# A change to a kernel

A Trainium2 kernel in Tile for eight cores. Each change is traced through the code before it is run; then its result is given, and at the end why.

## The inputs

From the reference program:

~~~python
kernel_name = 'mk_flamingo_gated_d1_seqx_r2_9602ef'
~~~

The reference program's inputs, by name, type and shape, before any split over the cores:

~~~text
x: bfloat16 [4, 1024, 1024]
ctx_1024: bfloat16 [4, 1024, 512]
g_xattn: bfloat16 [1]
g_ffn: bfloat16 [1]
L0_xattn_Wq: bfloat16 [128, 512]
L0_xattn_bq: bfloat16 [128]
L0_xattn_Wk: bfloat16 [128, 512]
L0_xattn_bk: bfloat16 [128]
L0_ffn_W: bfloat16 [1024, 1024]
L0_ffn_b: bfloat16 [1024]
L0_ffn_lora_A: bfloat16 [8, 16, 1024]
L0_ffn_lora_B: bfloat16 [8, 1024, 16]
L0_ffn_gate_w: bfloat16 [8, 1024]
L0_ffn_gate_b: bfloat16 [8]
~~~

## The kernel

This version passes the check below.

~~~python
import concourse.bass as bass
import concourse.tile as tile
from concourse import mybir
from concourse.libnrt import (
    PhysicalAddress,
    get_dma_mask_from_physical,
    logical_to_physical_core_id,
)
from concourse.masks import make_identity
BF = mybir.dt.bfloat16
F32 = mybir.dt.float32
F32R = mybir.dt.float32r
ALU = mybir.AluOpType
ACTF = mybir.ActivationFunctionType
AX = mybir.AxisListType
POOL = mybir.EngineType.Pool
def input_shard_spec():
    bat = ("core_a", "core_b")
    all8 = ("core_a", "core_b", "hbm")
    return {
        "x": (bat, "hbm", None),
        "ctx_1024": (bat, "hbm", None),
        "L0_ffn_W": (all8, None),
        "L0_ffn_lora_A": (all8, None, None),
        "L0_ffn_lora_B": (None, all8, None),
        "L0_ffn_gate_w": (all8, None),
    }
def _bcast(ap, n):
    return ap.rearrange("(o d) -> o d", o=1).to_broadcast([128, n])
def kernel(tc, ins, outs):
    nc = tc.nc
    out = outs[0]
    x, ctx = ins["x"], ins["ctx_1024"]
    FW = 146
    PB = 8 * FW
    PAY = PB + 128
    pieces = [(lt, 512 * j, 512) for lt in range(3) for j in range(2)]
    pieces += [(3, 256 * j, 256) for j in range(4)]
    NP = len(pieces)
    with (
        tc.sbuf_pool(name="const", bufs=1) as cp,
        tc.sbuf_pool(name="work", bufs=2) as wp,
        tc.sbuf_pool(name="small", bufs=4) as sp,
        tc.psum_pool(name="pst", bufs=2) as pst,
    ):
        KT_own = cp.tile([128, 512], F32R, name="KT_own")
        KT_sib = cp.tile([128, 512], F32R, name="KT_sib")
        PT_own = [cp.tile([128, 2, 8, 128], BF, name=f"PT_own{i}") for i in range(2)]
        PT_sib = [cp.tile([128, 2, 8, 128], BF, name=f"PT_sib{i}") for i in range(2)]
        pay = cp.tile([128, PAY], BF, name="pay")
        WT = cp.tile([128, 8, PAY], BF, name="WT")
        ots = [cp.tile([128, pieces[i][2]], BF, name=f"ot{i}") for i in range(NP)]
        recv = [cp.tile([128, 7, pieces[i][2]], BF, name=f"recv{i}") for i in range(NP)]
        nc.scalar.preload_act_table_set("natural_log_exp_and_others")
        ctx_sb = cp.tile([128, 4, 512], BF, name="ctx_sb")
        ctx_v = ctx.rearrange("b (t p) c -> p (b t) c", p=128)
        wqk = cp.tile([128, 2, 512], BF, name="wqk")
        bqk = cp.tile([128, 2], BF, name="bqk")
        gts = cp.tile([128, 2], BF, name="gts")
        x_sb = cp.tile([128, 4, 2, 512], BF, name="x_sb")
        W_sb = cp.tile([128, 1024], BF, name="W_sb")
        ag = cp.tile([17, 1024], BF, name="ag")
        lb = cp.tile([128, 8, 16], BF, name="lb")
        b_sb = cp.tile([128, 1024], BF, name="b_sb")
        gb_sb = cp.tile([128, 8], BF, name="gb_sb")
        ident = cp.tile([128, 128], BF, name="ident")
        warm = cp.tile([128, 512], BF, name="warm")
        eps = cp.tile([128, 1], F32, name="eps")
        iota8 = cp.tile([128, 8], F32, name="iota8")
        bg = cp.tile([128, 1024], F32, name="bg")
        x1 = [cp.tile([128, 1024], F32, name=f"x1_{i}") for i in range(4)]
        wT = cp.tile([128, 2, 4, 128], BF, name="wT")
        cT = cp.tile([128, 2, 4, 256], BF, name="cT")
        QT = cp.tile([128, 512], F32R, name="QT")
        bqf = cp.tile([128, 2], F32, name="bqf")
        th = cp.tile([128, 2], F32, name="th")
        ng1 = cp.tile([128, 1], F32, name="ng1")
        xT = cp.tile([128, 4, 8, 128], BF, name="xT")
        pay_f = pay[:, 0:PB].rearrange("p (q f) -> p q f", q=8)
        nc.scalar.dma_start(wqk[:, 0], ins["L0_xattn_Wk"][:, :])
        for i in range(2):
            nc.sync.dma_start(ctx_sb[:, 2 * i : 2 * i + 2], ctx_v[:, 2 * i : 2 * i + 2])
        nc.scalar.dma_start(wqk[:, 1], ins["L0_xattn_Wq"][:, :])
        make_identity(nc, ident[:])
        with nc.allow_non_contiguous_dma("bias columns"):
            nc.gpsimd.dma_start(bqk[:, 0:1], ins["L0_xattn_bk"].rearrange("(d o) -> d o", o=1))
            nc.gpsimd.dma_start(bqk[:, 1:2], ins["L0_xattn_bq"].rearrange("(d o) -> d o", o=1))
        nc.gpsimd.dma_start(gts[:, 0:1], _bcast(ins["g_xattn"], 1))
        nc.gpsimd.dma_start(gts[:, 1:2], _bcast(ins["g_ffn"], 1))
        nc.sync.dma_start(W_sb[:], ins["L0_ffn_W"][:, :])
        pid_sp = nc.sync.partition_id()
        h_sp = pid_sp % 2
        x_v = x.rearrange("b (t p) c -> p (b t) c", p=128)
        def load_x(eng, h, u):
            for j in range(2):
                off = h * 512 if j == 0 else 512 - h * 512
                eng.dma_start(x_sb[:, 2 * u : 2 * u + 2, j, :], x_v[:, 2 * u : 2 * u + 2, bass.ds(off, 512)])
        load_x(nc.sync, h_sp, 0)
        nc.sync.dma_start(lb[:], ins["L0_ffn_lora_B"].rearrange("e o r -> o e r"))
        nc.sync.dma_start(ag[0:16], ins["L0_ffn_lora_A"].rearrange("e r d -> (e r) d"))
        nc.sync.dma_start(ag[16:17], ins["L0_ffn_gate_w"][:, :])
        nc.vector.memset(warm[:], 0.0)
        nc.vector.memset(eps[:], 1e-5)
        nc.vector.memset(pay_f[:, :, 145:146], 0.0)
        order = {mybir.EngineType.PE, mybir.EngineType.Activation, mybir.EngineType.DVE, POOL, mybir.EngineType.SP}
        with (
            tc.collective(
                replica_groups=[list(range(8))],
                shared_outs=[KT_sib[:], WT[:]] + [t[:] for t in PT_sib] + [t[:] for t in recv],
                sems=5 + NP,
            ) as cc,
            tc.manual_schedule(engines=order),
        ):
            s_w, s_k, s_p0, s_p1, s_l = cc.sems[:5]
            s_out = cc.sems[5:]
            def route(arm, t):
                me = arm.logical % 8
                ph = logical_to_physical_core_id(
                    arm.logical - me + t, arm.node_id_4, trn_type="TRN2"
                )
                pa = PhysicalAddress.from_phys(ph, node_id=arm.node_id_4)
                return pa, get_dma_mask_from_physical(arm.pa.phys, ph)
            def send_sib(dst, src, sem):
                counts = set()
                for arm in tc.SwitchCoreId([POOL]):
                    pa, mask = route(arm, (arm.logical % 8) ^ 1)
                    cc.remote_dma(
                        dst, src, remote_sem=sem, pid=pa.pnc, routing_id=pa.rid, dma_engine_mask=mask
                    )
                    counts.add(mask.bit_count())
                (n,) = counts
                return n
            def send_out(i, src):
                for arm in tc.SwitchCoreId([POOL]):
                    me = arm.logical % 8
                    if me == 0:
                        total = 0
                        for r in range(1, 8):
                            ph = logical_to_physical_core_id(
                                arm.logical + r, arm.node_id_4, trn_type="TRN2"
                            )
                            total += get_dma_mask_from_physical(ph, arm.pa.phys).bit_count()
                        cc.wait_inc(s_out[i], total, acquire=[recv[i][:]])
                    else:
                        pa, mask = route(arm, 0)
                        cc.remote_dma(
                            recv[i][:, me - 1],
                            src,
                            remote_sem=s_out[i],
                            pid=pa.pnc,
                            routing_id=pa.rid,
                            dma_engine_mask=mask,
                            local_sem=s_l,
                        )
                        if i == NP - 1:
                            cc.wait_inc(
                                s_l,
                                NP * mask.bit_count(),
                                acquire_for_writing=[t[:] for t in ots],
                                block_collective=True,
                            )
            h_dve = nc.vector.partition_id() % 2
            h_act = nc.scalar.partition_id() % 2
            def w_t(j, eng):
                pw = pst.tile([128, 4, 128], BF, name="tp")
                for c in range(4):
                    nc.tensor.transpose(pw[:, c], wqk[:, j, c * 128 : (c + 1) * 128], ident[:])
                if eng == 0:
                    nc.vector.tensor_copy(wT[:, j], pw[:])
                else:
                    nc.scalar.copy(wT[:, j], pw[:])
            def c_t(g):
                for h in range(2):
                    pc = pss.tile([128, 2, 2, 128], BF, name="ct")
                    for t in range(2):
                        for c in range(2):
                            cc_ = (2 * h + c) * 128
                            nc.tensor.transpose(pc[:, c, t], ctx_sb[:, 2 * g + t, cc_ : cc_ + 128], ident[:])
                    nc.vector.tensor_copy(cT[:, g, 2 * h : 2 * h + 2], pc[:].rearrange("p c t n -> p c (t n)"))
            def proj(pk, j, src, dst, g, eng):
                for c in range(4):
                    nc.tensor.matmul(pk[:], wT[:, j, c], src(c), start=(c == 0), stop=(c == 3))
                d = dst[:, g * 256 : (g + 1) * 256]
                if eng == 0:
                    nc.vector.tensor_scalar(
                        out=d, in0=pk[:], scalar1=bqf[:, j : j + 1], scalar2=None, op0=ALU.add
                    )
                else:
                    nc.scalar.activation(d, pk[:], ACTF.Identity, bias=bqf[:, j : j + 1], scale=1.0)
            def proj_k(g):
                pk = psm.tile([128, 256], F32, name="mm")
                proj(pk, 0, lambda c: cT[:, g, c], KT_own, g, 1 - g)
            def proj_q(g):
                pk = pst.tile([128, 256], F32, name="tp")
                proj(pk, 1, lambda c: cT[:, g, c], QT, g, g)
            with (
                tc.psum_pool(name="psk", bufs=2, reuse_waits="tile") as psm,
                tc.psum_pool(name="pss", bufs=4, reuse_waits="tile") as pss,
            ):
                wps = psm.tile([128, 512], F32, name="mm")
                for i in range(5):
                    nc.tensor.matmul(wps[:], warm[:, 0:128], warm[:], start=True, stop=True)
                c_t(0)
                w_t(0, 0)
                c_t(1)
                nc.vector.tensor_copy(bqf[:], bqk[:])
                proj_k(0)
                proj_k(1)
                w_t(1, 1)
                n_p = send_sib(KT_sib[:], KT_own[:], s_k)
                proj_q(0)
                proj_q(1)
                nc.scalar.activation(th[:], gts[:], ACTF.Exp, scale=2.0)
                nc.vector.tensor_scalar_add(th[:], th[:], 1.0)
                nc.vector.reciprocal(th[:], th[:])
                nc.vector.tensor_scalar(out=th[:], in0=th[:], scalar1=-2.0, scalar2=1.0, op0=ALU.mult, op1=ALU.add)
                nc.vector.tensor_scalar(out=ng1[:], in0=th[:, 0:1], scalar1=-1.0, scalar2=None, op0=ALU.mult)
                load_x(nc.scalar, h_act, 1)
                cc.wait_inc(s_k, n_p, acquire=[KT_sib[:]])
                nc.gpsimd.dma_start(b_sb[:], _bcast(ins["L0_ffn_b"], 1024))
                nc.gpsimd.dma_start(gb_sb[:], _bcast(ins["L0_ffn_gate_b"], 8))
            def x_t(j, u):
                pt = pst.tile([128, 2, 4, 128], BF, name="tp")
                for t in range(2):
                    for k in range(4):
                        nc.tensor.transpose(
                            pt[:, t, k], x_sb[:, 2 * u + t, j, k * 128 : (k + 1) * 128], ident[:]
                        )
                return pt
            def x_e(j, u, pt, eng):
                dst = xT[:, 2 * u : 2 * u + 2, 4 * j : 4 * j + 4]
                if eng == 0:
                    nc.vector.tensor_copy(dst, pt)
                else:
                    nc.scalar.copy(dst, pt)
            def pay_w():
                pwt = pst.tile([128, 8, 128], BF, name="tp")
                for q in range(8):
                    nc.tensor.transpose(pwt[:, q], W_sb[:, q * 128 : (q + 1) * 128], ident[:])
                return pwt
            def pay_t():
                pt = pst.tile([128, 272], BF, name="tp")
                pag = pt[:, 0:144].rearrange("p (q f) -> p q f", q=8)
                for q in range(8):
                    nc.tensor.transpose(pag[:, q, 0:17], ag[:, q * 128 : (q + 1) * 128], ident[0:17, 0:17])
                nc.tensor.transpose(pt[:, 144:272], lb[:].rearrange("p e r -> p (e r)"), ident[:])
                return pag, pt[:, 144:272]
            def pay_evac(pwt, pag, plb):
                nc.scalar.activation(pay_f[:, :, 0:128], pwt[:], ACTF.Copy, scale=th[:, 1:2])
                nc.scalar.copy(pay_f[:, :, 128:145], pag[:, :, 0:17])
                nc.scalar.activation(pay[:, PB:PAY], plb, ACTF.Copy, scale=th[:, 1:2])
            def pay_send():
                return cc.remote_dma_broadcast_einops(
                    WT[:], pay[:], remote_sem=s_w, repeat="R p f -> S p R f"
                )
            def xm_mm(lt, j, pm, gs=(0, 1)):
                PT = (PT_own, PT_sib)[j]
                for g in gs:
                    for k in range(8):
                        nc.tensor.matmul(
                            pm[:, g * 256 : (g + 1) * 256].rearrange("p (a b) -> p a b", a=2),
                            xT[:, lt, k],
                            PT[g][:, :, (k + 4 * j) % 8],
                            start=(k == 0),
                            stop=(k == 7),
                        )
            xmv, xrs = {}, {}
            def x_mean_act(lt):
                mv = sp.tile([128, 2], F32, name="mva")
                scr = wp.tile([128, 1024], BF, name="x1n")
                nc.scalar.activation(
                    scr[:], x_sb[:, lt].rearrange("p a b -> p (a b)"), ACTF.Copy, scale=-1.0 / 1024,
                    accum_out=mv[:, 1:2],
                )
                xmv[lt] = mv
            def x_var_act(lt):
                mv = xmv[lt]
                ss = sp.tile([128, 1], F32, name="ss")
                scr = wp.tile([128, 1024], BF, name="x1n")
                nc.scalar.activation(
                    scr[:], x_sb[:, lt].rearrange("p a b -> p (a b)"), ACTF.Square, bias=mv[:, 1:2],
                    scale=1.0, accum_out=ss[:],
                )
                rs = sp.tile([128, 1], F32, name="rsa")
                nc.scalar.activation(rs[:], ss[:], ACTF.Ln, bias=eps[:], scale=1.0 / 1024)
                nc.scalar.activation(rs[:], rs[:], ACTF.Exp, scale=-0.5)
                nc.scalar.activation(mv[:, 0:1], mv[:, 1:2], ACTF.Copy, scale=-1.0)
                xrs[lt] = rs
            with tc.psum_pool(name="psb", bufs=3, reuse_waits="tile") as psb:
                pes, nms, Ps, sms, pts = {}, {}, {}, {}, {}
                def e_own(qt):
                    pes[qt] = psb.tile([128, 2, 512], F32, name="big")
                    q0 = QT[:, qt * 128 : (qt + 1) * 128]
                    nc.tensor.matmul(pes[qt][:, 0], q0, KT_own[:], start=True, stop=True)
                def e_sib(qt):
                    q0 = QT[:, qt * 128 : (qt + 1) * 128]
                    nc.tensor.matmul(pes[qt][:, 1], q0, KT_sib[:], start=True, stop=True)
                def mx_own(qt):
                    nms[qt] = sp.tile([128, 2], F32, name="nm")
                    nc.vector.tensor_reduce(
                        out=nms[qt][:, 0:1], in_=pes[qt][:, 0], axis=AX.X, op=ALU.max, negate=True
                    )
                def mx_sib(qt):
                    nc.vector.tensor_reduce(
                        out=nms[qt][:, 1:2], in_=pes[qt][:, 1], axis=AX.X, op=ALU.max, negate=True
                    )
                    nc.vector.tensor_tensor(
                        out=nms[qt][:, 0:1], in0=nms[qt][:, 0:1], in1=nms[qt][:, 1:2], op=ALU.min
                    )
                def mx_all(qt):
                    nms[qt] = sp.tile([128, 2], F32, name="nm")
                    nc.vector.tensor_reduce(
                        out=nms[qt][:, 0:1], in_=pes[qt][:], axis=AX.XY, op=ALU.max, negate=True
                    )
                def exp(qt):
                    P = wp.tile([128, 1024], BF, name="P")
                    sm = sp.tile([128, 1], F32, name="sm")
                    nc.scalar.activation(
                        P[:], pes[qt][:].rearrange("p a b -> p (a b)"), ACTF.Exp, bias=nms[qt][:, 0:1], scale=1.0,
                        accum_out=sm[:],
                    )
                    Ps[qt], sms[qt] = P, sm
                def nrm(qt):
                    sc = sp.tile([128, 1], F32, name="sc")
                    nc.vector.reciprocal(sc[:], sms[qt][:])
                    nc.vector.tensor_scalar(
                        out=Ps[qt][:], in0=Ps[qt][:], scalar1=sc[:], scalar2=th[:, 0:1], op0=ALU.mult, op1=ALU.mult
                    )
                def p_t(qt):
                    pt = pst.tile([128, 8, 128], BF, name="tp")
                    for k in range(8):
                        nc.tensor.transpose(pt[:, k], Ps[qt][:, k * 128 : (k + 1) * 128], ident[:])
                    pts[qt] = pt
                def p_e(qt, eng):
                    dst = PT_own[qt // 2][:, qt % 2]
                    if eng == 0:
                        nc.vector.tensor_copy(dst, pts[qt][:])
                    else:
                        nc.scalar.copy(dst, pts[qt][:])
                e_own(0)
                e_own(1)
                mx_own(0)
                mx_own(1)
                e_own(2)
                x0 = x_t(0, 0)
                x_e(0, 0, x0[:], 1)
                pwt = pay_w()
                plds = pay_t()
                e_sib(0)
                e_sib(1)
                e_sib(2)
                mx_sib(0)
                mx_own(2)
                mx_sib(1)
                pay_evac(pwt, *plds)
                x0 = x_t(1, 0)
                exp(0)
                mx_sib(2)
                exp(1)
                nrm(0)
                p_t(0)
                e_own(3)
                e_sib(3)
                x_e(1, 0, x0[:], 0)
                exp(2)
                nrm(1)
                p_t(1)
                mx_all(3)
                p_e(0, 0)
                xu = psb.tile([128, 2, 2, 4, 128], BF, name="big")
                for j in range(2):
                    for t in range(2):
                        for k in range(4):
                            nc.tensor.transpose(
                                xu[:, j, t, k], x_sb[:, 2 + t, j, k * 128 : (k + 1) * 128], ident[:]
                            )
                exp(3)
                p_e(1, 0)
                send_sib(PT_sib[0][:], PT_own[0][:], s_p0)
                nrm(2)
                p_t(2)
                p_e(2, 1)
                nrm(3)
                p_t(3)
                p_e(3, 0)
                send_sib(PT_sib[1][:], PT_own[1][:], s_p1)
                n_w = pay_send()
                x_mean_act(0)
                x_var_act(0)
                x_e(0, 1, xu[:, 0], 1)
                x_e(1, 1, xu[:, 1], 1)
            nc.gpsimd.iota(
                iota8[:], [[1, 8]], base=0, channel_multiplier=0, allow_small_or_imprecise_dtypes=True
            )
            nc.gpsimd.tensor_scalar(
                out=bg[:], in0=b_sb[:], scalar1=th[:, 1:2], scalar2=0.0, op0=ALU.mult, op1=ALU.add
            )
            cc.wait_inc(s_p0, n_p, acquire=[PT_sib[0][:]])
            cc.wait_inc(s_p1, n_p, acquire=[PT_sib[1][:]])
            cc.wait_inc(s_w, n_w, acquire=[WT[:]])
            def stats(src, tag):
                st = sp.tile([128, 2, 6], F32, name="st" + tag)
                for j in range(2):
                    nc.vector.bn_stats(st[:, j], src[:, 512 * j : 512 * j + 512])
                mv = sp.tile([128, 2], F32, name="mv" + tag)
                nc.vector.bn_aggr(mv[:], st[:].rearrange("p a b -> p (a b)"))
                rs = sp.tile([128, 1], F32, name="rs" + tag)
                nc.scalar.activation(rs[:], mv[:, 1:2], ACTF.Ln, bias=eps[:], scale=1.0)
                nc.scalar.activation(rs[:], rs[:], ACTF.Exp, scale=-0.5)
                return mv, rs
            xnb, st1, x1bs, X1Ts, xgTs = {}, {}, {}, {}, {}
            def x_stats(lt):
                xmv[lt], xrs[lt] = stats(x_sb[:, lt].rearrange("p a b -> p (a b)"), "x")
            def xm_ev(lt, j, pm):
                cols = bass.ds(h_dve * 512 if j == 0 else 512 - h_dve * 512, 512)
                nc.vector.scalar_tensor_tensor(
                    out=x1[lt][:, cols], in0=pm[:], scalar=xrs[lt][:], in1=x_sb[:, lt, j], op0=ALU.mult, op1=ALU.add
                )
                if j == 0:
                    st1[lt] = sp.tile([128, 2, 6], F32, name="st1")
                nc.vector.bn_stats(st1[lt][:, j], x1[lt][:, cols])
            def xm(lt, j):
                pm = psm.tile([128, 512], F32, name="mm")
                xm_mm(lt, j, pm)
                xm_ev(lt, j, pm)
            def ln(lt):
                mv = sp.tile([128, 2], F32, name="mv1")
                nc.vector.bn_aggr(mv[:], st1[lt][:].rearrange("p a b -> p (a b)"))
                rs = sp.tile([128, 1], F32, name="rs1")
                nc.scalar.activation(rs[:], mv[:, 1:2], ACTF.Ln, bias=eps[:], scale=1.0)
                nc.scalar.activation(rs[:], rs[:], ACTF.Exp, scale=-0.5)
                nm = sp.tile([128, 1], F32, name="nm1")
                nc.vector.tensor_scalar(out=nm[:], in0=mv[:, 0:1], scalar1=-1.0, scalar2=None, op0=ALU.mult)
                nc.scalar.activation(nm[:], nm[:], ACTF.Copy, scale=rs[:])
                nb = sp.tile([128, 1], F32, name="nb")
                nc.vector.tensor_scalar(
                    out=nb[:], in0=xmv[lt][:, 0:1], scalar1=xrs[lt][:], scalar2=ng1[:], op0=ALU.mult, op1=ALU.mult
                )
                xnb[lt] = nb
                x1n = wp.tile([128, 1024], BF, name="x1n")
                x1b = cp.tile([128, 1024], F32, name=f"x1b{lt}")
                st1[lt] = (x1n,)
                x1bs[lt] = x1b
                nc.scalar.activation(x1n[:, 0:512], x1[lt][:, 0:512], ACTF.Identity, bias=nm[:], scale=rs[:])
                nc.vector.tensor_scalar(
                    out=x1n[:, 512:1024], in0=x1[lt][:, 512:1024],
                    scalar1=mv[:, 0:1], scalar2=rs[:], op0=ALU.subtract, op1=ALU.mult,
                )
            def addb(lt):
                nc.gpsimd.tensor_tensor(out=x1bs[lt][:], in0=x1[lt][:], in1=bg[:], op=ALU.add)
            def x1_t(lt):
                pt = pst.tile([128, 8, 128], BF, name="tp")
                for k in range(8):
                    nc.tensor.transpose(pt[:, k], st1[lt][0][:, k * 128 : (k + 1) * 128], ident[:])
                X1T = wp.tile([128, 8, 128], BF, name="X1T")
                nc.scalar.copy(X1T[:], pt[:])
                X1Ts[lt] = X1T
            def xa(lt):
                pxa = pso.tile([128, 8, 17], F32, name="pxa", bufs=1)
                for k in range(8):
                    nc.tensor.matmul(
                        pxa[:], X1Ts[lt][:, k], WT[:, :, k * FW + 128 : k * FW + 145], start=(k == 0), stop=(k == 7)
                    )
                lg = sp.tile([128, 8], F32, name="lg")
                nc.vector.tensor_tensor(out=lg[:], in0=pxa[:, :, 16], in1=gb_sb[:], op=ALU.add)
                m8 = sp.tile([128, 8], F32, name="m8")
                i8 = sp.tile([128, 8], mybir.dt.uint32, name="i8")
                nc.vector.max_with_indices(m8[:], i8[:], lg[:])
                i2 = sp.tile([128, 2], F32, name="i2")
                nc.vector.tensor_copy(i2[:], i8[:, 0:2])
                e = sp.tile([128, 1], F32, name="e")
                nc.scalar.activation(e[:], m8[:, 0:1], ACTF.Exp, bias=m8[:, 1:2], scale=-1.0)
                gb = sp.tile([128, 8], F32, name="gb")
                nc.vector.tensor_scalar(
                    out=gb[:], in0=iota8[:], scalar1=i2[:, 1:2], scalar2=e[:], op0=ALU.is_equal, op1=ALU.mult
                )
                ga = sp.tile([128, 8], F32, name="ga")
                nc.vector.scalar_tensor_tensor(
                    out=ga[:], in0=iota8[:], scalar=i2[:, 0:1], in1=gb[:], op0=ALU.is_equal, op1=ALU.add
                )
                den = sp.tile([128, 1], F32, name="den")
                nc.vector.tensor_scalar_add(den[:], e[:], 1.0)
                nc.vector.reciprocal(den[:], den[:])
                xg = sp.tile([128, 8, 16], BF, name="xg")
                nc.vector.scalar_tensor_tensor(
                    out=xg[:], in0=pxa[:, :, 0:16], scalar=den[:],
                    in1=ga[:].unsqueeze(2).to_broadcast([128, 8, 16]), op0=ALU.mult, op1=ALU.mult,
                )
                xgTs[lt] = xg
            def xg_t(lt):
                pg = pst.tile([128, 128], BF, name="tp")
                nc.tensor.transpose(pg[:], xgTs[lt][:].rearrange("p e r -> p (e r)"), ident[:])
                xgT = sp.tile([128, 128], BF, name="xgT")
                nc.vector.tensor_copy(xgT[:], pg[:])
                xgTs[lt] = xgT
            pos = {}
            def w_mm(i, ks=range(8)):
                lt, c0, cw = pieces[i]
                r0, nr = c0 // 128, cw // 128
                if ks[0] == 0:
                    po = pso.tile([128, 512], F32, name="po")
                    pos[i] = (po, po[:, 0:cw].rearrange("p (a b) -> p a b", a=nr))
                for k in ks:
                    nc.tensor.matmul(
                        pos[i][1], X1Ts[lt][:, k], WT[:, r0 : r0 + nr, k * FW : k * FW + 128],
                        start=(k == 0), stop=False,
                    )
            def w_out(i, ev=True):
                lt, c0, cw = pieces[i]
                r0, nr = c0 // 128, cw // 128
                nc.tensor.matmul(pos[i][1], xgTs[lt][:], WT[:, r0 : r0 + nr, PB:PAY], start=False, stop=True)
                if ev:
                    w_ev(i)
            def w_ev(i):
                lt, c0, cw = pieces[i]
                ot = ots[i]
                nc.vector.scalar_tensor_tensor(
                    out=ot[:], in0=pos[i][0][:, 0:cw], scalar=xnb[lt][:], in1=x1bs[lt][:, c0 : c0 + cw],
                    op0=ALU.add, op1=ALU.add,
                )
                send_out(i, ot[:])
                ov = out.rearrange("b (h t p) c -> t p (b h) c", h=2, p=128)[lt]
                cols = slice(c0, c0 + cw)
                nc.sync.dma_start(ov[:, 0, cols], ot[:], cond=(pid_sp == 0))
                nc.sync.dma_start(ov[:, 1:8, cols], recv[i][:], cond=(pid_sp == 0))
            with (
                tc.psum_pool(name="psm", bufs=2, reuse_waits="tile") as psm,
                tc.psum_pool(name="pso", bufs=3, reuse_waits="tile") as pso,
            ):
                x_stats(1)
                xm(0, 0)
                x_mean_act(2)
                x_var_act(2)
                xm(1, 0)
                xm(0, 1)
                ln(0)
                addb(0)
                x_mean_act(3)
                x_var_act(3)
                xm(2, 0)
                xm(1, 1)
                x1_t(0)
                ln(1)
                addb(1)
                pm3 = psm.tile([128, 512], F32, name="mm")
                xm_mm(3, 0, pm3)
                xa(0)
                w_mm(0)
                x1_t(1)
                w_mm(1, range(0, 1))
                xg_t(0)
                w_mm(1, range(1, 3))
                xm_ev(3, 0, pm3)
                w_out(0)
                xm(2, 1)
                ln(2)
                addb(2)
                w_mm(1, range(3, 8))
                w_out(1)
                xa(1)
                w_mm(2)
                x1_t(2)
                w_mm(3, range(0, 1))
                xg_t(1)
                w_mm(3, range(1, 3))
                w_out(2)
                xm(3, 1)
                ln(3)
                addb(3)
                w_mm(3, range(3, 8))
                w_out(3)
                xa(2)
                w_mm(4)
                x1_t(3)
                w_mm(5, range(0, 1))
                xg_t(2)
                w_mm(5, range(1, 3))
                w_out(4)
                w_mm(5, range(3, 8))
                w_out(5)
                xa(3)
                w_mm(6)
                w_mm(7)
                w_mm(8, range(0, 2))
                xg_t(3)
                w_mm(8, range(2, 5))
                w_out(6)
                w_out(7)
                w_mm(8, range(5, 8))
                w_out(8)
                w_mm(9)
                w_out(9)
~~~

## The check

Each version is built for the chip and then run in the instruction-level simulator with its race detector on. The run must end, and the outputs must be finite and agree with the reference within bounds. A version can fail by a data race, a semaphore race, a deadlock, NaN or inf, wrong values, a read of memory that it has not written, or a refusal by the build. The simulator fills memory that was never written with NaN and refuses most reads of bytes that still belong to an earlier tile. Tile gives a tile its slot at its first write; tiles of one tag take their slots in the order in which the code first writes them, while other ready work may be reordered; a deadlock over slots is found when the kernel is built.

## Change 1, to the kernel above

~~~diff
--- before.py
+++ after.py
@@ -84,9 +84,10 @@
         make_identity(nc, ident[:])
         with nc.allow_non_contiguous_dma("bias columns"):
             nc.gpsimd.dma_start(bqk[:, 0:1], ins["L0_xattn_bk"].rearrange("(d o) -> d o", o=1))
-            nc.gpsimd.dma_start(bqk[:, 1:2], ins["L0_xattn_bq"].rearrange("(d o) -> d o", o=1))
         nc.gpsimd.dma_start(gts[:, 0:1], _bcast(ins["g_xattn"], 1))
         nc.gpsimd.dma_start(gts[:, 1:2], _bcast(ins["g_ffn"], 1))
+        with nc.allow_non_contiguous_dma("bias columns"):
+            nc.gpsimd.dma_start(bqk[:, 1:2], ins["L0_xattn_bq"].rearrange("(d o) -> d o", o=1))
         nc.sync.dma_start(W_sb[:], ins["L0_ffn_W"][:, :])
         pid_sp = nc.sync.partition_id()
         h_sp = pid_sp % 2
@@ -189,10 +190,22 @@
                     nc.scalar.activation(d, pk[:], ACTF.Identity, bias=bqf[:, j : j + 1], scale=1.0)
             def proj_k(g):
                 pk = psm.tile([128, 256], F32, name="mm")
-                proj(pk, 0, lambda c: cT[:, g, c], KT_own, g, 1 - g)
+                proj(pk, 0, lambda c: cT[:, g, c], KT_own, g, 0)
             def proj_q(g):
-                pk = pst.tile([128, 256], F32, name="tp")
+                pk = psm.tile([128, 256], F32, name="mm")
                 proj(pk, 1, lambda c: cT[:, g, c], QT, g, g)
+            def pay_w():
+                pwt = pst.tile([128, 8, 128], BF, name="tp")
+                for q in range(8):
+                    nc.tensor.transpose(pwt[:, q], W_sb[:, q * 128 : (q + 1) * 128], ident[:])
+                return pwt
+            def pay_t():
+                pt = pst.tile([128, 272], BF, name="tp")
+                pag = pt[:, 0:144].rearrange("p (q f) -> p q f", q=8)
+                for q in range(8):
+                    nc.tensor.transpose(pag[:, q, 0:17], ag[:, q * 128 : (q + 1) * 128], ident[0:17, 0:17])
+                nc.tensor.transpose(pt[:, 144:272], lb[:].rearrange("p e r -> p (e r)"), ident[:])
+                return pag, pt[:, 144:272]
             with (
                 tc.psum_pool(name="psk", bufs=2, reuse_waits="tile") as psm,
                 tc.psum_pool(name="pss", bufs=4, reuse_waits="tile") as pss,
@@ -203,18 +216,19 @@
                 c_t(0)
                 w_t(0, 0)
                 c_t(1)
-                nc.vector.tensor_copy(bqf[:], bqk[:])
+                nc.vector.tensor_copy(bqf[:, 0:1], bqk[:, 0:1])
                 proj_k(0)
+                w_t(1, 1)
                 proj_k(1)
-                w_t(1, 1)
                 n_p = send_sib(KT_sib[:], KT_own[:], s_k)
-                proj_q(0)
-                proj_q(1)
+                pwt = pay_w()
                 nc.scalar.activation(th[:], gts[:], ACTF.Exp, scale=2.0)
                 nc.vector.tensor_scalar_add(th[:], th[:], 1.0)
                 nc.vector.reciprocal(th[:], th[:])
                 nc.vector.tensor_scalar(out=th[:], in0=th[:], scalar1=-2.0, scalar2=1.0, op0=ALU.mult, op1=ALU.add)
-                nc.vector.tensor_scalar(out=ng1[:], in0=th[:, 0:1], scalar1=-1.0, scalar2=None, op0=ALU.mult)
+                nc.vector.tensor_copy(bqf[:, 1:2], bqk[:, 1:2])
+                proj_q(0)
+                proj_q(1)
                 load_x(nc.scalar, h_act, 1)
                 cc.wait_inc(s_k, n_p, acquire=[KT_sib[:]])
                 nc.gpsimd.dma_start(b_sb[:], _bcast(ins["L0_ffn_b"], 1024))
@@ -233,20 +247,9 @@
                     nc.vector.tensor_copy(dst, pt)
                 else:
                     nc.scalar.copy(dst, pt)
-            def pay_w():
-                pwt = pst.tile([128, 8, 128], BF, name="tp")
-                for q in range(8):
-                    nc.tensor.transpose(pwt[:, q], W_sb[:, q * 128 : (q + 1) * 128], ident[:])
-                return pwt
-            def pay_t():
-                pt = pst.tile([128, 272], BF, name="tp")
-                pag = pt[:, 0:144].rearrange("p (q f) -> p q f", q=8)
-                for q in range(8):
-                    nc.tensor.transpose(pag[:, q, 0:17], ag[:, q * 128 : (q + 1) * 128], ident[0:17, 0:17])
-                nc.tensor.transpose(pt[:, 144:272], lb[:].rearrange("p e r -> p (e r)"), ident[:])
-                return pag, pt[:, 144:272]
-            def pay_evac(pwt, pag, plb):
+            def pay_evac_w(pwt):
                 nc.scalar.activation(pay_f[:, :, 0:128], pwt[:], ACTF.Copy, scale=th[:, 1:2])
+            def pay_evac_t(pag, plb):
                 nc.scalar.copy(pay_f[:, :, 128:145], pag[:, :, 0:17])
                 nc.scalar.activation(pay[:, PB:PAY], plb, ACTF.Copy, scale=th[:, 1:2])
             def pay_send():
@@ -321,10 +324,9 @@
                     )
                     Ps[qt], sms[qt] = P, sm
                 def nrm(qt):
-                    sc = sp.tile([128, 1], F32, name="sc")
-                    nc.vector.reciprocal(sc[:], sms[qt][:])
                     nc.vector.tensor_scalar(
-                        out=Ps[qt][:], in0=Ps[qt][:], scalar1=sc[:], scalar2=th[:, 0:1], op0=ALU.mult, op1=ALU.mult
+                        out=Ps[qt][:], in0=Ps[qt][:], scalar1=sms[qt][:], scalar2=th[:, 0:1],
+                        op0=ALU.divide, op1=ALU.mult,
                     )
                 def p_t(qt):
                     pt = pst.tile([128, 8, 128], BF, name="tp")
@@ -340,33 +342,34 @@
                 e_own(0)
                 e_own(1)
                 mx_own(0)
+                e_own(2)
                 mx_own(1)
-                e_own(2)
                 x0 = x_t(0, 0)
+                pay_evac_w(pwt)
                 x_e(0, 0, x0[:], 1)
-                pwt = pay_w()
-                plds = pay_t()
+                mx_own(2)
                 e_sib(0)
                 e_sib(1)
                 e_sib(2)
                 mx_sib(0)
-                mx_own(2)
+                plds = pay_t()
                 mx_sib(1)
-                pay_evac(pwt, *plds)
                 x0 = x_t(1, 0)
                 exp(0)
                 mx_sib(2)
                 exp(1)
                 nrm(0)
-                p_t(0)
                 e_own(3)
                 e_sib(3)
-                x_e(1, 0, x0[:], 0)
+                p_t(0)
+                mx_all(3)
                 exp(2)
+                p_e(0, 0)
                 nrm(1)
                 p_t(1)
-                mx_all(3)
-                p_e(0, 0)
+                exp(3)
+                p_e(1, 0)
+                send_sib(PT_sib[0][:], PT_own[0][:], s_p0)
                 xu = psb.tile([128, 2, 2, 4, 128], BF, name="big")
                 for j in range(2):
                     for t in range(2):
@@ -374,17 +377,17 @@
                             nc.tensor.transpose(
                                 xu[:, j, t, k], x_sb[:, 2 + t, j, k * 128 : (k + 1) * 128], ident[:]
                             )
-                exp(3)
-                p_e(1, 0)
-                send_sib(PT_sib[0][:], PT_own[0][:], s_p0)
                 nrm(2)
                 p_t(2)
                 p_e(2, 1)
+                x_e(1, 0, x0[:], 0)
                 nrm(3)
                 p_t(3)
                 p_e(3, 0)
                 send_sib(PT_sib[1][:], PT_own[1][:], s_p1)
+                pay_evac_t(*plds)
                 n_w = pay_send()
+                nc.vector.tensor_scalar(out=ng1[:], in0=th[:, 0:1], scalar1=-1.0, scalar2=None, op0=ALU.mult)
                 x_mean_act(0)
                 x_var_act(0)
                 x_e(0, 1, xu[:, 0], 1)
~~~

### Trace

1. Hunks in order.
 - The Wq bias DMA into `bqk[:, 1:2]` moves behind the two `gts` DMAs on the gpsimd queue.
 - `proj_k` evacuates both halves on VectorE. `proj_q` moves from pool `pst`, tag "tp", to `psm`, tag "mm".
 - `pay_w` and `pay_t` are defined earlier, with unchanged bodies.
 - `bqf` is filled one column at a time, `w_t(1, 1)` precedes `proj_k(1)`, `pwt = pay_w()` follows the KT send, `proj_q` follows the `th` chain, and the `ng1` write moves to the end.
 - `pay_evac` splits into `pay_evac_w` and `pay_evac_t`.
 - `nrm` divides by `sms` and drops tag "sc".
 - The attention sequence is reordered: `pay_t`, `p_t(0)`, `x_e(1, 0, ...)`, `pay_evac_t`, `xu`, `mx_*` and the s_p0 send.

2. Bias columns. `proj_k` reads `bqf[:, 0:1]`, written by `tensor_copy(bqf[:, 0:1], bqk[:, 0:1])` just before `proj_k(0)`. `proj_q` reads `bqf[:, 1:2]`, written by the copy placed before `proj_q(0)`. The source columns have their own DMAs, and Tile derives the waits. Each column is written before it is read.

3. Tag "mm" in `psk`, 2 slots. First writes run wps, k0, k1, q0, q1. wps has no reader and frees after its fifth matmul. k0 takes the second slot, k1 the wps slot, q0 the k0 slot after k0's VectorE add, and q1 the k1 slot after k1's VectorE add. Both adds precede `proj_q` in the code. VectorE reads PSUM and writes SBUF here, which is allowed. No cycle arises in this tag.

4. `ng1` is first read in `ln` (`scalar2=ng1[:]`), inside the later pool block. The moved write sits before `x_mean_act(0)`, and `th` is complete by then. `pay_evac_w` reads `th[:, 1:2]` after the `th` chain. Both are sound.

5. `nrm`. `scalar1=sms[qt][:]` is an fp32 [128, 1] operand and so is `th[:, 0:1]`; the Trainium skill asks that two such scalars share a dtype, and they do. P/sm * th equals the old P * (1/sm) * th up to rounding. The skill does not say whether `divide` is accepted in this form, though it does describe divide ALU operations on VectorE. Nothing here shows a fault.

6. Tag "big" in `psb`, 3 slots of two banks. pes[0..2] fill them. `e_own(3)` needs pes[0], whose last reader `exp(0)` comes earlier. `xu` needs pes[1], whose reader `exp(1)` comes earlier. `mx_own(2)` follows `e_own(2)`, and `mx_sib(2)` precedes `exp(2)`. This tag closes.

7. Tag "tp" in `pst`: `bufs=2`, not altered. The new order of first writes is w_t(0), w_t(1), pay_w, x_t(0,0), pay_t, x_t(1,0), p_t(0), p_t(1), p_t(2), p_t(3). With slots A and B:
 - w_t(0) takes A and is freed by a VectorE copy; w_t(1) takes B and is freed by a ScalarE copy.
 - pay_w takes A; its reader is `pay_evac_w(pwt)`.
 - x_t(0,0) takes B; its reader is `x_e(0, 0, x0[:], 1)`. Both readers precede `pay_t` in the code.
 - pay_t takes A. Its readers are now in `pay_evac_t(*plds)`, placed after `send_sib(PT_sib[1]...)`.
 - x_t(1,0) takes B. Its reader `x_e(1, 0, x0[:], 0)` is now placed after `p_e(2, 1)`.
 - p_t(0) needs a third slot. A and B are both held.

8. Can B be freed before p_t(0)? The freeing VectorE copy follows `p_e(0, 0)`, `nrm(1)`, `p_e(1, 0)` and `nrm(2)` on VectorE. `p_e(0, 0)` is `nc.vector.tensor_copy(dst, pts[0][:])`, which reads p_t(0). So p_t(0) on TensorE waits for B, B waits for the VectorE copy, and in code order that copy stands behind `p_e(0, 0)`, which waits for p_t(0). That is a cycle.

9. Can A be freed instead? The three ScalarE instructions of `pay_evac_t` stand behind `p_e(2, 1)`, a ScalarE copy that reads `pts[2]`. TensorE writes p_t(2) after p_t(0). This path is a second cycle through the same wait.

10. Could reordering lift `x_e` or `pay_evac_t` ahead? Their data are ready early: x_t(1,0) is written, and `th` is long done. However, the whole section is under `tc.manual_schedule(engines=order)`, with `order` holding PE, Activation, DVE, POOL and SP. Its body is not printed, but the argument names every engine, which reads as code order on each of them. The skill describes the ScalarE and VectorE queues as strict FIFO, and TensorE matmuls as starting and completing in program order, so the hardware does not lift a later copy over a blocked one.

11. Did the old order avoid this? It had `pay_evac(pwt, *plds)` before `x_t(1, 0)`, freeing both payload tiles. x_t(1,0) and p_t(0) then took the two slots, and `x_e(1, 0, x0[:], 0)` came before `p_t(1)`. `p_e(0, 0)` preceded p_t(2), and `p_e(1, 0)` preceded p_t(3). At most two "tp" tiles were ever live in code order. The new order has three at p_t(0), so the removed placements were the ones that closed the count.

12. Could a spare bank help? `pst` holds 2 banks and `psb` 3 × 2 = 6, which makes all 8. Tags of `pst` cannot borrow from `psb`.

13. Remaining places. Pool still issues the KT send, s_k wait, s_p0 send, s_p1 send, `pay_send`, then the waits in that order; counts are unchanged. `pay_send` follows `pay_evac_t`, so `pay` is complete before it is sent. No semaphore fault appears.

14. Forecast. The decisive fact is the third live "tp" tile at p_t(0) against two slots, with both releasing reads behind readers of p_t(0) or p_t(2) on in-order engines. It holds on every schedule that keeps code order, and the build should find the cycle before any value is computed. The remaining doubt is whether the manual schedule lets ready work move ahead.

Verdict before the run: it deadlocks (chance of passing: 10 in 100).

### Result

The version deadlocked.

~~~text
concourse.bass_interp.DeadlockException: Deadlock detected!
Tile tp_864 (needed by I-865, InstMatmult from kernel.py::334) is waiting for a slot of tag 'tp' (without tag= or offset=, a tile's tag is its name) of pool 'pst' (bufs=2); all of that tag's slots are held by tp_831, tp_843.
Tile P_875 (needed by I-877, InstActivation from kernel.py::321) is waiting for a slot of tag 'P' (without tag= or offset=, a tile's tag is its name) of pool 'work' (bufs=2); all of that tag's slots are held by P_852, P_857.
If the tiles on a line above must be live at the same time, raise bufs= for their tag or give some of them another tag.
Core 0, ins I-866, InstMatmult from kernel.py::334 deadlocked waiting for instruction I-865, InstMatmult from kernel.py::334 to start in instruction I-866
Core 0, ins I-867, InstMatmult from kernel.py::334 deadlocked waiting for instruction I-866, InstMatmult from kernel.py::334 to start in instruction I-867
Core 0, ins I-869, InstMatmult from kernel.py::334 deadlocked waiting for instruction I-867, InstMatmult from kernels/tile_own_d
~~~

## Trying a fix

Step 7 found it: tp_864 is p_t(0), and the holders tp_831 and tp_843 are pay_t and x_t(1,0). P_875 is exp(2), blocked because P_852 still awaits p_t(0). One slot must free before p_t(0); lifting `x_e(1, 0, x0[:], 0)` does that and keeps `pay_evac_t` late.

~~~diff
--- before.py
+++ after.py
@@ -360,4 +360,5 @@
                 exp(1)
                 nrm(0)
+                x_e(1, 0, x0[:], 0)
                 e_own(3)
                 e_sib(3)
@@ -381,5 +382,4 @@
                 p_t(2)
                 p_e(2, 1)
-                x_e(1, 0, x0[:], 0)
                 nrm(3)
                 p_t(3)
~~~

The x_t(1,0) slot now frees before p_t(0). The four p_t tiles can share it, since each p_e precedes the next p_t, while pay_t keeps the other until pay_evac_t. With two P slots, exp(2) follows p_t(0) and exp(3) follows p_t(1). No buffer or count changes. The hidden risk is the untested divide in nrm, in acceptance or rounding, which seems small. Chance of passing: 87 in 100.

The patched version stopped with an error in the simulator.

~~~text
concourse.bass_interp.WorkerFailure: Worker process crashed during simulation: 1 (exit code 1), 2 (exit code 1), 3 (exit code 1), 4 (exit code 1), 7 (exit code 1), 8 (exit code 1)
Worker 1 raised NotImplementedError: DVE TensorScalarPtr wait:S[Activation_88]>=6 out=[dt.bfloat16@P_852_set:[[1024, 128], [1, 1024]]] in=[dt.bfloat16@P_852_set:[[1024, 128], [1, 1024]], dt.float32@sm_853_set:[[1, 128], [1, 1]], dt.float32@th_158_set:[[2, 128], [1, 1]]] op0=AluOpType.divide reverse0=False op1=AluOpType.mult reverse1=False apply_transpose=False is_tensor_scalar_addr=False is_scalar_tensor_tensor=False is_tensor_tensor_scan=False negate_second_output=False  update:S[DVE_88]++1 layer=timed_kernel: divide has no VectorE implementation on trn2 (neuron-cc rejects it); use GpSimd
(The other workers' errors are in this exception's `raised`, and on stderr.)
~~~

### A second try, on top of the first

The first try's cause and patch stand: the slot deadlock is gone, and a fault that it hid now shows. Worker 1 names a VectorE TensorScalarPtr with `op0` divide, output and first input P_852, scalars sm_853 and th_158. P_852 and sm_853 come from exp(0), so this is nrm(0), and the message says that divide has no VectorE implementation on trn2. The change brought it in by replacing `reciprocal` and a multiply with `op0=ALU.divide`. The error names GpSimd instead, but that would move this step to the engine that also issues the sends. The repair restores the reciprocal into `sc` and the multiply inside `nrm`, which serves all four calls; no other printed line divides. The other workers' errors are not printed; they likely match.

~~~diff
--- before.py
+++ after.py
@@ -325,7 +325,8 @@
                     Ps[qt], sms[qt] = P, sm
                 def nrm(qt):
+                    sc = sp.tile([128, 1], F32, name="sc")
+                    nc.vector.reciprocal(sc[:], sms[qt][:])
                     nc.vector.tensor_scalar(
-                        out=Ps[qt][:], in0=Ps[qt][:], scalar1=sms[qt][:], scalar2=th[:, 0:1],
-                        op0=ALU.divide, op1=ALU.mult,
+                        out=Ps[qt][:], in0=Ps[qt][:], scalar1=sc[:], scalar2=th[:, 0:1], op0=ALU.mult, op1=ALU.mult
                     )
                 def p_t(qt):
~~~

This form passed in the kernel before the change, and both its scalars are fp32. Tag sc has four slots for four calls, and each sc is read by the next VectorE instruction, so no new slot cycle arises; its few bytes fitted before. Slots of tp are untouched. What remains is a race or value fault in the reordered section that the early stop hid, which the traced dependencies make unlikely. Chance of passing: 93 in 100.

The patched version passed the check.

The run confirms both mends together: the build places every "tp" tile and `nrm` runs without a divide (simulator only, not run on a chip). The patch cures both faults. It gives up two parts of the change: the late `x_e(1, 0, x0[:], 0)` and the single-instruction `nrm`. Moving `pay_evac_t(*plds)` ahead of `exp(0)` instead would also free a slot in time; no run tested that.

## Why change 1 failed

The rule, from the code and the message: a tag with two slots admits a third tile only after one slot frees, here by the last read of its tile, in each engine's kept order. Before the change, `pay_evac` ahead of `x_t(1, 0)` and the early `x_e` kept it. A second rule, from the second message: VectorE has no divide on trn2, and neuron-cc rejects it. The old reciprocal and multiply had kept clear of that.

On a chip. The build stops while the instructions are being ordered, so no program exists and nothing reaches a chip.

The trace in hindsight. Steps 7 to 9 decided it and hold, as the message bears out, apart from a count in step 9. It speaks of "The three ScalarE instructions of `pay_evac_t`": after the split `pay_evac_t` has two, a copy and an activation. Both stand where the step says, so its cycle holds.

Step 5 is false in "Nothing here shows a fault": the second run refused `divide` on VectorE, and only the build's earlier stop had hidden it.

Step 13 is false in "Pool still issues the KT send, s_k wait" and "then the waits": by default `cc.wait_inc` executes nothing and holds no engine; later accesses to the buffers in `acquire=` wait. The verdict did not rest on it.

Step 10 rested on a reading of `tc.manual_schedule`, whose body is not printed; the deadlock shows that ready work did not escape it here. The trace did not follow the "P" wait of `exp(2)`, the message's second line.

To carry over. When a reorder delays the copies that empty a PSUM tag, list the tag's first writes in order and, at each one past `bufs`, check that the reads freeing at least one slot can all run without waiting, through any engine's order, for the tile being placed or for a tile written after it. Check too that the engine has each operation that a rewritten line asks of it.
